# A change to a kernel

A Trainium2 kernel in raw Bass. Each change is traced through the code before it is run; then its result is given, and at the end why.

## The inputs

From the reference program:

~~~python
kernel_name = 'mk_xattn_ffn_d1_seqx_r2_65e051'
~~~

The reference program's inputs, by name, type and shape:

~~~text
x: float32 [32, 256, 512]
ctx_1024: float32 [32, 256, 512]
L0_xattn_Wt: float32 [256, 256]
L0_xattn_Wp: float32 [256, 256]
L0_xattn_Wg: float32 [256, 256]
L0_xattn_Wz: float32 [8, 32, 32]
L0_xattn_gamma: float32 [256]
L0_xattn_beta: float32 [256]
L0_ffn_w_gate: float32 [1408, 512]
L0_ffn_w_up: float32 [1408, 512]
L0_ffn_w_down: float32 [512, 1408]
~~~

## The kernel

This version passes the check below. Parts that the changes do not touch are left out, as marked.

~~~python
from contextlib import ExitStack
import concourse.bass as bass
from concourse import mybir
P = 128
F32 = mybir.dt.float32
F16 = mybir.dt.float16
F32R = mybir.dt.float32r
U32 = mybir.dt.uint32
ALU = mybir.AluOpType
ACT = mybir.ActivationFunctionType
AX_X = mybir.AxisListType.X
RMAX = bass.bass_isa.ReduceOp.max
BLK = 16
EPS = 1e-5
SCALE = 0.125
SIXTH = 1.0 / 6.0
TINY = 1e-12
EXPONENT = 0x7F800000
SNAP = 1.5 * 2.0 ** 22
SNAP_BELOW = 1.0 - 2.0 ** -22
XS = 2.0 ** 8
QS = 2.0 ** 10
def at_least(eng, sem, n):
    if isinstance(n, int) and n <= 0:
        return
    eng.wait_ge(sem, n)
def wait_apart(eng, always, sem, n):
    eng.wait_ge(always, 1)
    eng.wait_ge(sem, n)
def build(nc, x, ctx_in, Wt, Wp, Wg, Wz, gamma, beta, w_gate, w_up, w_down, out):
    NB, C, D = x.shape
    H = w_gate.shape[0]
    G = Wz.shape[0]
    CG = C // G
    HT = C // P
    NT = NB * HT
    KD = D // P
    KH = H // P
    GROUPS = 4
    GW = H // GROUPS
    XB, HB = D // BLK, H // BLK
    SETS = [(0, 4), (4, 4), (8, 3)]
    assert HT == 2 and KD == 4 and KH == 11 and GW <= 512 and GW % BLK == 0 and CG == 32
    WCOLS = KD * H
    WCH = WCOLS // H
    HALF = WCOLS // 2
    PARTS = ((0, 0), (0, 1), (1, 0))
    with ExitStack() as stack:
        def sb(name, shape, dt=F32):
            return stack.enter_context(nc.sbuf_tensor(name, shape, dt))
        def psum(name, shape, dt=F32):
            return stack.enter_context(nc.psum_tensor(name, shape, dt))
        def sem(name):
            return stack.enter_context(nc.semaphore(name))
        pairs = psum("pairs", [P, 2, 2, 512])
        tbank = psum("tbank", [P, 2, 4, P])
        obank = psum("obank", [P, D])
        ubank = psum("ubank", [P, D])
        ident = sb("ident", [P, P])
        minus_ident = sb("minus_ident", [P, P], F16)
        gmean = sb("gmean", [P, P])
        minus_half = sb("minus_half", [P, 2])
        eps_col = sb("eps_col", [P, 2])
        snap_minus = sb("snap_minus", [P, 1])
        gb = sb("gb", [P, 2, HT])
        early = sb("early", [P, 2 * GW + 2 * D])
        w_nat = early[:, 0:3 * HT * C].rearrange("p (n h c) -> p n h c", n=3, h=HT)
        wz_bd = sb("wz_bd", [P, HT, P])
        wzT = sb("wzT", [P, HT, P])
        wpT, wgT, wuT = ([sb(f"{n}_{part}", [P, HT, C], F32R) for part in ("hi", "lo")] for n in ("wpT", "wgT", "wuT"))
        w1 = [[sb(f"w_{n}_{part}", [P, KD, H], F16) for part in ("hi", "lo")] for n in ("gate", "up")]
        w2_parts = sb("w2_parts", [P, 2, KH, D], F16)
        w2 = [w2_parts[:, part] for part in range(2)]
        up_staged = w2_parts[:].rearrange("p a k n -> p (a k n)").bitcast(F32)
        raw = sb("raw", [P, 3, HALF])
        w_rinv = sb("w_rinv", [P, WCOLS // BLK])
        w_scale = [sb(f"w_scale{n}", [P, WCOLS // BLK]) for n in range(2)]
        w_max = sb("w_max", [P, 3, 2])
        w_pow = sb("w_pow", [P, 3, 2])
        w_unit = sb("w_unit", [P, 3])
# ... lines 81 to 106 left out
        xT = [[sb(f"xT{s}_{part}", [P, KD, P], F16) for part in ("hi", "lo")] for s in range(2)]
        silu = early[:, 0:2 * GW].rearrange("p (a b) -> p a b", a=2)
        h = sb("h", [P, H])
        hm = sb("hm", [P, H])
        hq = sb("hq", [P, H])
        h_amax = sb("h_amax", [P, HB])
        h_scale = sb("h_scale", [P, HB])
        h_rinv = sb("h_rinv", [P, HB])
        h_unit = sb("h_unit", [P, HB])
        h_row = sb("h_row", [P, 2])
        h_pow = sb("h_pow", [P, 2])
        o_unit = sb("o_unit", [P, 2])
        hT_parts = sb("hT_parts", [P, 2, KH, P], F16)
        hT = [hT_parts[:, part] for part in range(2)]
        o_sb = early[:, 2 * GW:].rearrange("p (a b) -> p a b", a=2)
        wy = (early[:, 0:H], h[:, :], hq[:, :])
        wm = (hm[:, :], hT_parts[:].rearrange("p a k n -> p (a k n)").bitcast(F32))
        consts_made = sem("consts_made")
        ident_made = sem("ident_made")
        diag_zeroed = sem("diag_zeroed")
        vectors_loaded = sem("vectors_loaded")
        attw_loaded = sem("attw_loaded")
        diag_loaded = sem("diag_loaded")
        raw_loaded = [sem(f"raw_loaded{f}") for f in range(6)]
        minus_made = sem("minus_made")
        attw_in_psum = sem("attw_in_psum")
        attw_copied = sem("attw_copied")
        w_amax_done = sem("w_amax_done")
        w_rowmax_done = sem("w_rowmax_done")
        w_allmax_done = sem("w_allmax_done")
        w_scale_done = sem("w_scale_done")
        w_rinv_done = sem("w_rinv_done")
        w_small = sem("w_small")
        w_unit_done = sem("w_unit_done")
        w_y_done = sem("w_y_done")
        w_exp_done = sem("w_exp_done")
        w_snap_done = sem("w_snap_done")
        w_t_done = sem("w_t_done")
        w_r_done = sem("w_r_done")
        w_q_done = sem("w_q_done")
        w_turned = sem("w_turned")
        w_hi_done = sem("w_hi_done")
# ... lines 149 to 168 left out
        pg_summed = sem("pg_summed")
# ... lines 170 to 225 left out
        def blocks(ap):
            return ap.rearrange("p (b e) -> p b e", e=BLK)
        def over_block(ap):
            n = ap.shape[1]
            return ap.unsqueeze(2).to_broadcast([P, n, BLK])
# ... lines 231 to 239 left out
                    for k0, nk in SETS:
                        cols = [r * H + (k0 + k) * P for k in range(nk)]
                        weight_sets.append((m, cols, r,
                                            [w2[part][:, k0:k0 + nk, r * P:(r + 1) * P] for part in range(2)]))
        sets_of_half = sum(1 for m, cols, *_ in weight_sets if m * WCOLS + cols[0] < HALF)
        def staged_half(f):
            return up_staged[:, (f - 2) * HALF:(f - 1) * HALF] if f in (2, 3) else raw[:, (0, 1, 0, 0, 2, 0)[f], :]
        def staged(m, col, width):
            return staged_half(2 * m + col // HALF)[:, col % HALF:col % HALF + width]
        def sets_of_chunk(n):
            return [(k, m, cols, dst) for k, (m, cols, chunk, dst) in enumerate(weight_sets) if WCH * m + chunk == n]
        PHASES = 3 * WCH + 1
        FINAL = sets_of_chunk(3 * WCH - 1)
        assert len(FINAL) == 3
        def rest_bank(k):
            return obank if k >= FINAL[0][0] else pairs[:, 1, k % 2, :]
        block = stack.enter_context(nc.Block())
        @block.sync
        def _(sp):
            def load_x(b):
                at_least(sp, q_norm, HT * b)
                at_least(sp, xc_ready, HT * b)
                sp.dma_start(x_in[:], x_dram[b]).then_inc(x_loaded, 16)
            def load_ctx(b):
                at_least(sp, c_ready, HT * b)
                at_least(sp, xc_ready, HT * b)
                sp.dma_start(c_in[:], c_dram[b]).then_inc(c_loaded, 16)
            def load_raw(f):
                m, n = divmod(f, 2)
                dst = staged_half(f)
                if m == 2:
                    sp.dma_start(dst.rearrange("p (r k) -> p r k", k=H),
                                 raw_dram[m][:, 2 * n:2 * n + 2, :]).then_inc(raw_loaded[f], 16)
                else:
                    r, rest = divmod(HALF, D)
                    whole = dst[:, 0:r * D] if n == 0 else dst[:, rest:]
                    part = dst[:, r * D:] if n == 0 else dst[:, 0:rest]
# ... lines 277 to 279 left out
            def store(j, s):
                sp.wait_ge(o_ready, j + 1)
                sp.dma_start(o_dram[j], o_sb[:, s, :]).then_inc(o_written[s], 16)
            load_x(0)
            with nc.allow_non_contiguous_dma("512 numbers"):
                for n, w in enumerate((gamma, beta)):
                    sp.dma_start(gb[:, n, :], w.rearrange("(h p) -> p h", p=P)).then_inc(vectors_loaded, 16)
            for f in range(5):
                load_raw(f)
# ... lines 289 to 292 left out
            def body(i):
                ahead = not isinstance(i, int) or i + 2 < NB
                for s in range(HT):
                    j = HT * i + s
                    if ahead and s == 0:
                        load_x(i + 2)
                    if ahead and s == 1:
                        load_ctx(i + 2)
                    if not isinstance(j, int) or j > 0:
                        store(j - 1, 1 - s)
# ... lines 303 to 311 left out
        def _(pe):
            def scores(t, s, pair):
                pe.wait_ge(q_ready, (t - s) + HT)
                for n, (wT, src, done) in enumerate(((wpT, q_parts, p_done), (wgT, c_parts, g_done),
                                                     (wuT, c_parts, u_done))):
                    if n == 1:
                        pe.wait_ge(c_ready, (t - s) + HT)
                    if n == 2:
                        at_least(pe, u_copied, t)
                        at_least(pe, w_ready, t)
                    dst = ubank[:, :] if n == 2 else pairs[:, pair, n, :]
                    for k in range(HT):
                        for wpart, part in PARTS:
                            mm = pe.matmul(dst, wT[wpart][:, k, s * P:(s + 1) * P], src[part][:, k, :],
                                           start=(k == 0 and wpart == 0 and part == 0), stop=(k == HT - 1 and wpart == 1))
                    mm.then_inc(done, 1)
            def group_means(t):
                pe.wait_ge(u_copied, t + 1)
                pe.wait_ge(pg_summed, t + 1)
                pe.wait_ge(rowst_ready, t + 1)
                pe.matmul(ubank[:, 0:3], gmean[:, :], rowst[:, :], start=True, stop=True).then_inc(grp_done, 1)
            def group_spread(t):
                pe.wait_ge(sq_steps, 2 * t + 2)
                pe.wait_ge(grp_copied, t + 1)
                pe.matmul(ubank[:, 4:5], gmean[:, :], att[:, 1:2], start=True, stop=True).then_inc(spread_done, 1)
            def turn_x(t, bank):
                pe.wait_ge(xq_ready, t + 1)
                for k in range(KD):
                    mm = pe.transpose(bank[:, k * P:(k + 1) * P], xq[:, k * P:(k + 1) * P], ident[:, :])
                mm.then_inc(x_turned, 1)
            def turn_h(j, r):
                pe.wait_ge(hq_ready, 3 * j + r + 1)
                k0, nk = SETS[r]
                for k in range(nk):
                    mm = pe.transpose(tbank[:, (r + 1) % 2, k, :], hq[:, (k0 + k) * P:(k0 + k + 1) * P], ident[:, :])
                mm.then_inc(h_turned, 1)
            def hidden(j, s, c):
                pair = (s + 1 + c) % 2
                for k in range(KD):
                    for part, wpart in PARTS:
                        for n in range(2):
                            mm = pe.matmul(pairs[:, pair, n, 0:GW], xT[s][part][:, k, :],
                                           w1[n][wpart][:, k, c * GW:(c + 1) * GW],
                                           start=(k == 0 and part == 0 and wpart == 0), stop=(k == KD - 1 and part == 1))
                mm.then_inc(gu_done, 1)
            def output(j):
                at_least(pe, o_ready, j)
                for r, (k0, nk) in enumerate(SETS):
                    pe.wait_ge(h_lo_done, 3 * j + r + 1)
                    for k in range(k0, k0 + nk):
                        for part, wpart in PARTS:
                            mm = pe.matmul(obank[:, :], hT[part][:, k, :], w2[wpart][:, k, :],
                                           start=(k == 0 and part == 0 and wpart == 0), stop=(k == KH - 1 and part == 1))
                mm.then_inc(o_done, 1)
            def turn_weights(weight_set):
                k, m, cols, _ = weight_set
                pe.wait_ge(w_q_done, WCH * m + weight_sets[k][2] + 1)
                at_least(pe, w_hi_done, k - 1)
                for c, col in enumerate(cols):
                    mm = pe.transpose(tbank[:, k % 2, c, :], staged(m, col, P), ident[:, :])
                mm.then_inc(w_turned, 1)
            def turn_weights_again(weight_set):
                k, m, cols, _ = weight_set
                at_least(pe, w_lo_done, k if weight_set in FINAL else k - 1)
                for c, col in enumerate(cols):
                    pe.matmul(rest_bank(k)[:, c * P:(c + 1) * P], staged(m, col, P), ident[:, :],
                              start=(c == 0), stop=False)
            def rest_of_weights(weight_set):
                k, _, cols, dst = weight_set
                pe.wait_ge(w_hi_done, k + 1)
                pe.matmul(rest_bank(k)[:, 0:len(cols) * P].rearrange("p (c n) -> p c n", n=P), minus_ident[:, :], dst[0],
                          start=False, stop=True).then_inc(w_rest_done, 1)
            pe.wait_ge(ident_made, 2)
            pe.wait_ge(attw_loaded, 48)
            for n in range(2):
                for k in range(HT):
                    for s in range(HT):
                        mm = pe.transpose(tbank[:, n, k * HT + s, :], w_nat[:, 1 + n, s, k * P:(k + 1) * P], ident[:, :])
                mm.then_inc(attw_in_psum, 1)
            pe.wait_ge(diag_loaded, 16 * G)
            for s in range(HT):
                mm = pe.transpose(obank[:, s * P:(s + 1) * P], wz_bd[:, s, :], ident[:, :])
            mm.then_inc(attw_in_psum, 1)
            pe.wait_ge(attw_copied, 3)
            pe.wait_ge(attw_split, 1)
            for k in range(HT):
                for s in range(HT):
                    mm = pe.matmul(tbank[:, 0, k * HT + s, :], w_nat[:, 0, s, k * P:(k + 1) * P], wzT[:, s, :],
                                   start=True, stop=True)
            mm.then_inc(attw_in_psum, 1)
            pe.wait_ge(attw_split, 3)
            pe.wait_ge(consts_made, 1)
            pe.wait_ge(minus_made, 1)
            for n in range(PHASES):
                sets = sets_of_chunk(n - 2)
                for one, before in zip(sets + [None], [None] + sets):
                    if one:
                        turn_weights(one)
                    if before:
                        rest_of_weights(before)
                    if one:
                        turn_weights_again(one)
                t, step = divmod(n - 1, 6)
                if step == 0 and 0 <= t < HT:
                    at_least(pe, pg_summed, t)
                    scores(t, t, 0)
                    group_means(t)
                if step == 1 and t < HT:
                    group_spread(t)
                if n == 7:
                    turn_x(0, obank)
            def body(i):
                more = not isinstance(i, int) or i + 1 < NB
                for s in range(HT):
                    j = HT * i + s
                    first = isinstance(j, int) and j == 0
                    if more:
                        at_least(pe, h_done, GROUPS * (j - 1) + 3)
                        if first:
                            pe.wait_ge(pg_summed, 2)
                        scores(j + 2, s, s)
                    pe.wait_ge(x_lo_done, j + 1)
                    if first:
                        pe.wait_ge(w_lo_done, FINAL[0][0])
                    for c in range(GROUPS):
                        if c == 1 and more:
                            pe.wait_ge(pg_summed, j + 3)
                        else:
                            at_least(pe, h_done, GROUPS * j + (c - 1 if c else 0))
                        hidden(j, s, c)
                        if first:
                            a, b, last = FINAL
                            for step, one in (((turn_weights, a), (turn_weights, b), (turn_weights_again, a)),
                                              ((rest_of_weights, a),),
                                              ((turn_weights, last), (turn_weights_again, b), (rest_of_weights, b)),
                                              ((turn_weights_again, last), (rest_of_weights, last)))[c]:
                                step(one)
                        if c > 0 and not first:
                            if c != 2:
                                at_least(pe, h_lo_done, 3 * (j - 1) + (c - 2 if c == 3 else 0))
                            turn_h(j - 1, c - 1)
                        if c == 1 and more:
                            group_means(j + 2)
                        if c == 2 and more:
                            group_spread(j + 2)
                    if not first:
# ... lines 458 to 473 left out
        def _(act):
            def copy_p(t, pair):
                act.wait_ge(p_done, t + 1)
                at_least(act, pg_summed, t)
                nc.scalar.copy(p_sb[:, :], pairs[:, pair, 0, :]).then_inc(p_copied, 1)
            def copy_u(t):
                act.wait_ge(u_done, t + 1)
                at_least(act, u_stats, t)
                at_least(act, v_ready, t)
                nc.scalar.copy(u_sb[:, :], ubank[:, :]).then_inc(u_copied, 1)
            def affine(t):
                act.wait_ge(aff_steps, 8 * t + 8)
                at_least(act, x1_ready, t)
                nc.scalar.activation(v_sb[:, :], u_sb[:, :], ACT.Identity, bias=att[:, 10:11],
                                     scale=att[:, 8:9]).then_inc(v_ready, 1)
            def split_hi(dst, bank, n, turned, count, done):
                act.wait_ge(turned, count)
                nc.scalar.copy(dst, tbank[:, bank, 0:n, :]).then_inc(done, 1)
            def ctx_hi(b):
                act.wait_ge(c_loaded, 16 * b + 16)
                at_least(act, u_done, HT * b)
                nc.scalar.copy(c_parts[0][:, :, :], c_in[:, :, :]).then_inc(c_hi_done, 1)
            def q_hi(b):
                act.wait_ge(q_norm, HT * b + HT)
                at_least(act, p_done, HT * b)
                nc.scalar.copy(q_parts[0][:, :, :], q[:, :, :]).then_inc(q_hi_done, 1)
            def snap(buf, exp_done, count, done):
                act.wait_ge(exp_done, count)
                nc.scalar.activation(buf, buf, ACT.Relu, bias=snap_minus[:, :], scale=SNAP).then_inc(done, 1)
            def weights_hi(weight_set):
                k, _, cols, dst = weight_set
                split_hi(dst[0], k % 2, len(cols), w_turned, k + 1, w_hi_done)
            def weights_lo(weight_set):
                k, _, cols, dst = weight_set
                act.wait_ge(w_rest_done, k + 1)
                nc.scalar.copy(dst[1], rest_bank(k)[:, 0:len(cols) * P].rearrange("p (c n) -> p c n",
                                                                                 n=P)).then_inc(w_lo_done, 1)
            act.wait_ge(diag_zeroed, 1)
            for g in range(G):
                r = (g % (P // CG)) * CG
                act.dma_start(wz_bd[r:r + CG, g // (P // CG), r:r + CG], Wz[g]).then_inc(diag_loaded, 16)
            for n, w in enumerate((Wt, Wp, Wg)):
                act.dma_start(w_nat[:, n], w.rearrange("(h p) c -> p h c", p=P)).then_inc(attw_loaded, 16)
            act.dma_start(c_in[:], c_dram[0]).then_inc(c_loaded, 16)
            act.wait_ge(ident_made, 2)
            nc.scalar.activation(minus_ident[:, :], ident[:, :], ACT.Identity, scale=-1.0).then_inc(minus_made, 1)
            for n, (dst, src) in enumerate(((wpT[0], tbank[:, 0]), (wgT[0], tbank[:, 1]), (wzT, obank), (wuT[0], tbank[:, 0]))):
                act.wait_ge(attw_in_psum, n + 1)
                nc.scalar.copy(dst[:, :, :].rearrange("p a b -> p (a b)"),
                               obank[:, 0:HT * P] if n == 2 else src.rearrange("p a b -> p (a b)")).then_inc(attw_copied, 1)
                if n == 1:
                    ctx_hi(0)
            q_hi(0)
            act.wait_ge(consts_made, 1)
            for n in range(PHASES):
                if n < 3 * WCH:
                    snap(wm[n % 2], w_exp_done, n + 1, w_snap_done)
                sets = sets_of_chunk(n - 2)
                for one, before in zip(sets + [None], [None] + sets):
                    if one:
                        weights_hi(one)
                    if before:
                        weights_lo(before)
                t, step = divmod(n - 1, 6)
                if 0 <= t < HT:
                    if step == 0:
                        copy_p(t, 0)
                        copy_u(t)
                    if step == 2:
                        affine(t)
                if n == 5:
                    snap(xm[:, :], x_exp_done, 1, x_snap_done)
                if n == 7:
                    act.wait_ge(x_turned, 1)
                    nc.scalar.copy(xT[0][0][:, :, :].rearrange("p k n -> p (k n)"), obank[:, :]).then_inc(x_hi_done, 1)
                    ctx_hi(1)
                if n == 9:
                    q_hi(1)
            def body(i):
                ahead = not isinstance(i, int) or i + 2 < NB
                more = not isinstance(i, int) or i + 1 < NB
                for s in range(HT):
                    j = HT * i + s
                    first = isinstance(j, int) and j == 0
                    if more:
                        copy_p(j + 2, s)
                    if not first:
                        snap(hm[:, :], h_exp_done, j, h_snap_done)
                    if more:
                        copy_u(j + 2)
                    if ahead and s == 1:
                        ctx_hi(i + 2)
                    for c in range(GROUPS):
                        act.wait_ge(gu_done, GROUPS * j + c + 1)
                        at_least(act, h_done, GROUPS * j + c - 1)
                        if first and c == 0:
                            act.wait_ge(w_q_done, 3 * WCH)
                        nc.scalar.activation(silu[:, c % 2, :], pairs[:, (s + 1 + c) % 2, 0, 0:GW], ACT.Silu,
                                             scale=w_unit[:, 0:1]).then_inc(silu_done, 1)
                        if first:
                            for one in (FINAL[0:2], (), FINAL[2:], ())[c]:
                                weights_hi(one)
                            for one in ((), FINAL[0:1], FINAL[1:2], FINAL[2:])[c]:
                                weights_lo(one)
                        if c == 0 and ahead and s == 1:
                            q_hi(i + 2)
                        if c > 0 and not first:
                            k0, nk = SETS[c - 1]
                            split_hi(hT[0][:, k0:k0 + nk, :], c % 2, nk, h_turned, 3 * (j - 1) + c, h_hi_done)
                        if c == 2 and (more or s == 0):
                            snap(xm[:, :], x_exp_done, j + 2, x_snap_done)
                        if c == 2 and more:
                            affine(j + 2)
                    if more or s == 0:
# ... lines 588 to 597 left out
        def _(dve):
            def to_y(y, src, rinv, done):
                nc.vector.scalar_tensor_tensor(out=blocks(y), in0=blocks(src), scalar=SNAP_BELOW, in1=over_block(rinv),
                                               op0=ALU.mult, op1=ALU.mult).then_inc(done, 1)
            def power(m, y, done):
                nc.vector.tensor_scalar(m.bitcast(U32), y.bitcast(U32), EXPONENT, None, ALU.bitwise_and).then_inc(done, 1)
            def snap_add(y, m, done):
                nc.vector.scalar_tensor_tensor(out=y, in0=m, scalar=SNAP, in1=y, op0=ALU.add, op1=ALU.add).then_inc(done, 1)
            def snap_back(y, m, done):
                nc.vector.scalar_tensor_tensor(out=y, in0=m, scalar=SNAP, in1=y, op0=ALU.add,
                                               op1=ALU.subtract).then_inc(done, 1)
            def to_q(q_out, y, scale, factor, done):
                nc.vector.scalar_tensor_tensor(out=blocks(q_out), in0=blocks(y), scalar=-factor, in1=over_block(scale),
                                               op0=ALU.mult, op1=ALU.mult).then_inc(done, 1)
            def block_max(dst, src, done):
                nc.vector.tensor_reduce(dst, blocks(src), AX_X, ALU.max, apply_absolute_value=True).then_inc(done, 1)
            def fp4_scale(dst, amax, done):
                nc.vector.tensor_scalar(dst, amax, SIXTH, TINY, ALU.mult, ALU.max).then_inc(done, 1)
            def split_lo(dst, hi, bank, n, hi_done, count, done):
                dve.wait_ge(hi_done, count)
                nc.vector.tensor_tensor(dst, tbank[:, bank, 0:n, :], hi, ALU.subtract).then_inc(done, 1)
            def ln1(b):
                dve.wait_ge(x_loaded, 16 * b + 16)
                for s in range(HT):
                    nc.vector.bn_stats(ln1_st[:, s, :], x_in[:, s, :]).then_inc(ln1_stats, 16 // HT)
                for s in range(HT):
                    wait_apart(dve, vectors_loaded, ln1_stats, 16 * b + 16)
                    nc.vector.bn_aggr(ln1_mv[:, s, :], ln1_st[:, s, :]).then_inc(ln1_mean, 1)
            def normalise1(b):
                dve.wait_ge(ln1_rstd, b + 1)
                at_least(dve, q_ready, HT * b)
                for s in range(HT):
                    nc.vector.tensor_scalar(q[:, s, :], x_in[:, s, :], ln1_mv[:, s, 0:1], ln1_rs[:, s, 1:2],
                                            ALU.subtract, ALU.mult).then_inc(q_norm, 1)
            def sum_pg(t, pair):
                at_least(dve, grp_done, t)
                at_least(dve, sq_steps, 2 * t)
                dve.wait_ge(p_copied, t + 1)
                dve.wait_ge(g_done, t + 1)
                nc.vector.scalar_tensor_tensor(out=p_sb[:, :], in0=pairs[:, pair, 1, :], scalar=1.0, in1=p_sb[:, :],
                                               op0=ALU.mult, op1=ALU.mult, accum_out=rowst[:, 0:1]).then_inc(pg_summed, 1)
            def u_moments(t):
                dve.wait_ge(u_copied, t + 1)
                nc.vector.bn_stats(u_st[:, :], u_sb[:, :]).then_inc(u_stats, 1)
            def u_mean(t):
                wait_apart(dve, vectors_loaded, u_stats, t + 1)
                nc.vector.bn_aggr(rowst[:, 1:3], u_st[:, :]).then_inc(rowst_ready, 1)
            def copy_group(t):
                dve.wait_ge(grp_done, t + 1)
                at_least(dve, aff_steps, 8 * t)
                nc.vector.tensor_copy(grp[:, :], ubank[:, 0:3]).then_inc(grp_copied, 1)
            def variance(t):
                dve.wait_ge(spread_done, t + 1)
                dve.wait_ge(aff_steps, 8 * t + 2)
                nc.vector.scalar_tensor_tensor(out=att[:, 11:12], in0=ubank[:, 4:5], scalar=grp[:, 2:3], in1=att[:, 3:4],
                                               op0=ALU.add, op1=ALU.mult).then_inc(w_ready, 1)
            def residual(t, s):
                dve.wait_ge(v_ready, t + 1)
                dve.wait_ge(xc_ready, t + 1)
                at_least(dve, o_ready, t - 3)
                nc.vector.tensor_tensor(x1[:, t % 4, :], v_sb[:, :], xc[:, s, :], ALU.add).then_inc(x1_ready, 1)
            def x1_moments(t):
                wait_apart(dve, vectors_loaded, x1_ready, t + 1)
                nc.vector.bn_stats(ln2_st[:, :], x1[:, t % 4, :]).then_inc(ln2_stats, 1)
            def x1_mean(t):
                wait_apart(dve, vectors_loaded, ln2_stats, t + 1)
                nc.vector.bn_aggr(ln2_mv[:, :], ln2_st[:, :]).then_inc(ln2_mean, 1)
            def normalise2(t):
                dve.wait_ge(ln2_rstd, t + 1)
                at_least(dve, xq_ready, t)
                nc.vector.tensor_scalar(xn[:, :], x1[:, t % 4, :], ln2_mv[:, 0:1], ln2_rs[:, 1:2],
                                        ALU.subtract, ALU.mult).then_inc(xn_ready, 1)
            def x_first(t):
                dve.wait_ge(xn_ready, t + 1)
                block_max(x_amax[:, :], xn[:, :], x_amax_done)
            def x_scales(t):
                dve.wait_ge(x_amax_done, t + 1)
                fp4_scale(x_scale[:, :], x_amax[:, :], x_scale_done)
                dve.wait_ge(x_scale_done, t + 1)
                nc.vector.reciprocal(x_rinv[:, :], x_scale[:, :]).then_inc(x_rinv_done, 1)
            def x_y(t):
                dve.wait_ge(x_rinv_done, t + 1)
                to_y(xn[:, :], xn[:, :], x_rinv[:, :], x_y_done)
            def x_power(t):
                dve.wait_ge(x_y_done, t + 1)
                power(xm[:, :], xn[:, :], x_exp_done)
            def x_finish(t):
                dve.wait_ge(x_snap_done, t + 1)
                snap_add(xn[:, :], xm[:, :], x_t_done)
                dve.wait_ge(x_t_done, t + 1)
                snap_back(xn[:, :], xm[:, :], x_r_done)
                dve.wait_ge(x_r_done, t + 1)
                at_least(dve, x_turned, t)
                to_q(xq[:, :], xn[:, :], x_scale[:, :], XS, xq_ready)
            def h_first(j):
                dve.wait_ge(h_done, GROUPS * j + GROUPS)
                block_max(h_amax[:, :], h[:, :], h_amax_done)
            def h_scales(j, s):
                dve.wait_ge(h_amax_done, j + 1)
                fp4_scale(h_scale[:, :], h_amax[:, :], h_scale_done)
                nc.vector.tensor_reduce(h_row[:, 0:1], h_amax[:, :], AX_X, ALU.max).then_inc(h_row_done, 1)
                dve.wait_ge(h_scale_done, j + 1)
                nc.vector.reciprocal(h_rinv[:, :], h_scale[:, :]).then_inc(h_rinv_done, 1)
                dve.wait_ge(h_row_done, j + 1)
                fp4_scale(h_row[:, 1:2], h_row[:, 0:1], h_rowscale_done)
            def h_units(j, s):
                dve.wait_ge(h_rowscale_done, j + 1)
                power(h_pow[:, 0:1], h_row[:, 1:2], h_pow_done)
                dve.wait_ge(h_pow_done, j + 1)
                nc.vector.reciprocal(h_pow[:, 1:2], h_pow[:, 0:1]).then_inc(h_inv_done, 1)
                nc.vector.tensor_scalar(o_unit[:, s:s + 1], h_pow[:, 0:1], w_unit[:, 2:3], None,
                                        ALU.mult).then_inc(o_unit_done, 1)
                dve.wait_ge(h_inv_done, j + 1)
                nc.vector.tensor_scalar(h_unit[:, :], h_scale[:, :], h_pow[:, 1:2], QS, ALU.mult,
                                        ALU.mult).then_inc(h_unit_done, 1)
            def h_y(j):
                dve.wait_ge(h_rinv_done, j + 1)
                to_y(h[:, :], h[:, :], h_rinv[:, :], h_y_done)
            def h_power(j):
                dve.wait_ge(h_y_done, j + 1)
                power(hm[:, :], h[:, :], h_exp_done)
            def h_snap_add(j):
                dve.wait_ge(h_snap_done, j + 1)
                snap_add(h[:, :], hm[:, :], h_t_done)
            def h_snap_back(j):
                dve.wait_ge(h_t_done, j + 1)
                snap_back(h[:, :], hm[:, :], h_r_done)
            def h_finish(j):
                dve.wait_ge(h_r_done, j + 1)
                dve.wait_ge(h_unit_done, j + 1)
                for r, (k0, nk) in enumerate(SETS):
                    at_least(dve, h_turned, 3 * (j - 1) + r + 1)
                    a, b = k0 * P, (k0 + nk) * P
                    to_q(hq[:, a:b], h[:, a:b], h_unit[:, a // BLK:b // BLK], 1.0, hq_ready)
            def gated(j, s, c):
                dve.wait_ge(silu_done, GROUPS * j + c + 1)
                if c == 0 and isinstance(j, int) and j == 0:
                    dve.wait_ge(w_q_done, 3 * WCH)
                if c == 0:
                    at_least(dve, hq_ready, 3 * j)
                nc.vector.scalar_tensor_tensor(out=h[:, c * GW:(c + 1) * GW], in0=pairs[:, (s + 1 + c) % 2, 1, 0:GW],
                                               scalar=w_unit[:, 1:2], in1=silu[:, c % 2, :], op0=ALU.mult,
                                               op1=ALU.mult).then_inc(h_done, 1)
            def emit(j, s, written):
                dve.wait_ge(o_done, j + 1)
                dve.wait_ge(o_unit_done, j + 1)
                at_least(dve, o_written[s], written)
                nc.vector.scalar_tensor_tensor(out=o_sb[:, s, :], in0=obank[:, :], scalar=o_unit[:, s:s + 1],
                                               in1=x1[:, (j + 4) % 4, :], op0=ALU.mult, op1=ALU.add).then_inc(o_ready, 1)
            def weight_scales(m):
                at_least(dve, w_y_done, WCH * m)
                at_least(dve, w_q_done, WCH * (m - 1))
                for n in range(WCH):
                    if n % 2 == 0:
                        f = 2 * m + n // 2
                        dve.wait_ge(raw_loaded[f], 16 if m == 2 else 32)
                    block_max(w_rinv[:, n * HB:(n + 1) * HB], staged(m, n * H, H), w_amax_done)
                dve.wait_ge(w_amax_done, WCH * m + WCH)
                fp4_scale(w_scale[m % 2][:, :], w_rinv[:, :], w_scale_done)
                dve.wait_ge(w_scale_done, m + 1)
                nc.vector.tensor_reduce(w_max[:, m, 0:1], w_scale[m % 2][:, :], AX_X, ALU.max).then_inc(w_rowmax_done, 1)
                nc.vector.reciprocal(w_rinv[:, :], w_scale[m % 2][:, :]).then_inc(w_rinv_done, 1)
                dve.wait_ge(w_rinv_done, m + 1)
            def weight_unit(m):
                dve.wait_ge(w_allmax_done, m + 1)
                power(w_pow[:, m, 0:1], w_max[:, m, 1:2], w_small)
                dve.wait_ge(w_small, 3 * m + 1)
                nc.vector.reciprocal(w_pow[:, m, 1:2], w_pow[:, m, 0:1]).then_inc(w_small, 1)
                nc.vector.tensor_scalar(w_unit[:, m:m + 1], w_pow[:, m, 0:1], 1.0 / (QS * (QS if m == 2 else XS)), None,
                                        ALU.mult).then_inc(w_unit_done, 1)
                dve.wait_ge(w_small, 3 * m + 2)
                nc.vector.tensor_scalar(w_scale[m % 2][:, :], w_scale[m % 2][:, :], w_pow[:, m, 1:2], -QS, ALU.mult,
                                        ALU.mult).then_inc(w_small, 1)
            def weight_start(n):
                m, c = divmod(n, WCH)
                at_least(dve, w_q_done, n - 2)
                at_least(dve, w_r_done, n - 1)
                if n == 0:
                    dve.wait_ge(attw_in_psum, 4)
                to_y(wy[n % 3], staged(m, c * H, H), w_rinv[:, c * HB:(c + 1) * HB], w_y_done)
                dve.wait_ge(w_y_done, n + 1)
                power(wm[n % 2], wy[n % 3], w_exp_done)
            def weight_finish(n):
                y, mm = wy[n % 3], wm[n % 2]
                dve.wait_ge(w_snap_done, n + 1)
                snap_add(y, mm, w_t_done)
                dve.wait_ge(w_t_done, n + 1)
                snap_back(y, mm, w_r_done)
            dve.wait_ge(vectors_loaded, 32)
            ln1(0)
            normalise1(0)
            weight_scales(0)
            for n, (parts, count) in enumerate(((wpT, 1), (wgT, 2), (wuT, 4))):
                dve.wait_ge(attw_copied, count)
                nc.vector.tensor_tensor(parts[1][:, :, :].rearrange("p a b -> p (a b)"),
                                        tbank[:, n % 2].rearrange("p a b -> p (a b)"),
                                        parts[0][:, :, :].bitcast(F32).rearrange("p a b -> p (a b)"),
                                        ALU.subtract).then_inc(attw_split, 1)
            for n in range(PHASES):
                if n < 3 * WCH:
                    weight_start(n)
                if 1 <= n <= 3 * WCH:
                    weight_finish(n - 1)
                if n % WCH == 0 and n < 3 * WCH:
                    weight_unit(n // WCH)
                t, step = divmod(n - 1, 6)
                if n == 6:
                    x_finish(0)
                if n == 8:
                    dve.wait_ge(x_hi_done, 1)
                    nc.vector.tensor_tensor(xT[0][1][:, :, :].rearrange("p k n -> p (k n)"), obank[:, :],
                                            xT[0][0][:, :, :].rearrange("p k n -> p (k n)"),
                                            ALU.subtract).then_inc(x_lo_done, 1)
                    ln1(1)
                if n == 9:
                    normalise1(1)
                if 0 <= t < HT:
                    if step == 0:
                        sum_pg(t, 0)
                        u_moments(t)
                        u_mean(t)
                    if step == 1:
                        copy_group(t)
                    if step == 2:
                        variance(t)
                    if step == 3:
                        residual(t, t)
                        x1_moments(t)
# ... lines 826 to 907 left out
        def _(pool):
            nc.gpsimd.memset(wz_bd[:], 0.0).then_inc(diag_zeroed, 1)
            nc.gpsimd.memset(ident[:], 0.0).then_inc(ident_made, 1)
            pool.wait_ge(ident_made, 1)
# ... lines 912 to 922 left out
            pool.wait_ge(consts_made, 1)
            pool.wait_ge(vectors_loaded, 32)
            def inverse_root(dst, var_eps, n, count, eps_done, done):
                pool.wait_ge(eps_done, count)
                nc.gpsimd.tensor_tensor(dst, var_eps, minus_half[:, 0:n], ALU.pow).then_inc(done, 1)
            def ln1(b):
                pool.wait_ge(ln1_mean, HT * b + HT)
                nc.gpsimd.tensor_tensor(ln1_rs[:, :, 0], ln1_mv[:, :, 1], eps_col[:, :], ALU.add).then_inc(ln1_eps, 1)
                at_least(pool, q_norm, HT * b)
                inverse_root(ln1_rs[:, :, 1], ln1_rs[:, :, 0], HT, b + 1, ln1_eps, ln1_rstd)
            def add_ctx(b):
                pool.wait_ge(x_loaded, 16 * b + 16)
                pool.wait_ge(c_loaded, 16 * b + 16)
                at_least(pool, x1_ready, HT * b)
                for s in range(HT):
                    nc.gpsimd.tensor_tensor(xc[:, s, :], x_in[:, s, :], c_in[:, s, :], ALU.add).then_inc(xc_ready, 1)
            def ctx_lo(b):
                pool.wait_ge(c_hi_done, b + 1)
                for s in range(HT):
                    nc.gpsimd.tensor_tensor(c_parts[1][:, s, :], c_in[:, s, :], c_parts[0][:, s, :].bitcast(F32),
                                            ALU.subtract).then_inc(c_ready, 1)
            def q_lo(b):
                pool.wait_ge(q_hi_done, b + 1)
                for s in range(HT):
                    nc.gpsimd.tensor_tensor(q_parts[1][:, s, :], q[:, s, :], q_parts[0][:, s, :].bitcast(F32),
                                            ALU.subtract).then_inc(q_ready, 1)
            def columns(t, s):
                pool.wait_ge(grp_copied, t + 1)
                at_least(pool, w_ready, t)
                at_least(pool, v_ready, t)
                nc.gpsimd.tensor_tensor(att[:, 0:1], rowst[:, 1:2], grp[:, 1:2], ALU.subtract).then_inc(sq_steps, 1)
                nc.gpsimd.tensor_scalar(att[:, 2:3], grp[:, 0:1], SCALE * CG, None, ALU.mult).then_inc(aff_steps, 1)
                pool.wait_ge(sq_steps, 2 * t + 1)
                nc.gpsimd.tensor_tensor(att[:, 1:2], att[:, 0:1], att[:, 0:1], ALU.mult).then_inc(sq_steps, 1)
                pool.wait_ge(aff_steps, 8 * t + 1)
                nc.gpsimd.tensor_tensor(att[:, 3:4], att[:, 2:3], att[:, 2:3], ALU.mult).then_inc(aff_steps, 1)
                nc.gpsimd.tensor_tensor(att[:, 4:5], att[:, 2:3], gb[:, 0, s:s + 1], ALU.mult).then_inc(aff_steps, 1)
# ... lines 960 to 970 left out
            def root2(t):
                pool.wait_ge(ln2_mean, t + 1)
                nc.gpsimd.tensor_tensor(ln2_rs[:, 0:1], ln2_mv[:, 1:2], eps_col[:, 0:1], ALU.add).then_inc(ln2_eps, 1)
                inverse_root(ln2_rs[:, 1:2], ln2_rs[:, 0:1], 1, t + 1, ln2_eps, ln2_rstd)
            def all_max(m):
                pool.wait_ge(w_rowmax_done, m + 1)
                nc.gpsimd.partition_all_reduce(w_max[:, m, 1:2], w_max[:, m, 0:1], P, RMAX).then_inc(w_allmax_done, 1)
            def weight_q(n):
                m, c = divmod(n, WCH)
                pool.wait_ge(w_small, 3 * m + 3)
                pool.wait_ge(w_r_done, n + 1)
                nc.gpsimd.tensor_tensor(staged(m, c * H, H).rearrange("p (b e) -> p b e", e=BLK),
                                        wy[n % 3].rearrange("p (b e) -> p b e", e=BLK),
                                        over_block(w_scale[m % 2][:, c * HB:(c + 1) * HB]),
                                        ALU.mult).then_inc(w_q_done, 1)
            ln1(0)
            ctx_lo(0)
            q_lo(0)
            for n in range(PHASES):
                if n % WCH == 0 and n < 3 * WCH:
                    all_max(n // WCH)
                if n >= 1:
                    weight_q(n - 1)
                t, step = divmod(n - 1, 6)
                if n == 1:
                    add_ctx(0)
                if n == 9:
                    ctx_lo(1)
                    ln1(1)
                if 0 <= t < HT:
                    if step == 1:
                        columns(t, t)
                    if step == 2:
                        columns_affine(t, t)
                    if step == 3:
                        root2(t)
                if n == 10:
                    q_lo(1)
                if n == 11:
                    add_ctx(1)
            def body(i):
                ahead = not isinstance(i, int) or i + 2 < NB
                for s in range(HT):
                    t = HT * i + s + 2
# ... lines 1015 to 1028 left out
_INS = ["x", "ctx_1024", "L0_xattn_Wt", "L0_xattn_Wp", "L0_xattn_Wg", "L0_xattn_Wz", "L0_xattn_gamma",
        "L0_xattn_beta", "L0_ffn_w_gate", "L0_ffn_w_up", "L0_ffn_w_down"]
def kernel(**inputs):
# ... lines 1032 to 1037 left out
    for name in _INS:
        a = _np.ascontiguousarray(inputs[name])
        arrays[f"in_{name}"] = a
        args.append(nc.dram_tensor(f"in_{name}", a.shape, _mybir.dt.from_np(a.dtype), kind="ExternalInput").ap())
    out = nc.dram_tensor("out_0", arrays["in_x"].shape, _mybir.dt.float32, kind="ExternalOutput").ap()
# ... lines 1043 to 1046 left out
~~~

## The check

Each version is built for the chip and then run in the instruction-level simulator with its race detector on. The run must end, and the outputs must be finite and agree with the reference within bounds. A version can fail by a data race, a semaphore race, a deadlock, NaN or inf, wrong values, a read of memory that it has not written, or a refusal by the build. The simulator fills memory that was never written with NaN and refuses most reads of bytes that still belong to an earlier tile.

## Change 1, to the kernel above

~~~diff
--- before.py
+++ after.py
@@ -65,6 +65,7 @@
         gb = sb("gb", [P, 2, HT])
         early = sb("early", [P, 2 * GW + 2 * D])
         w_nat = early[:, 0:3 * HT * C].rearrange("p (n h c) -> p n h c", n=3, h=HT)
+        wz_nat = early[:, 3 * HT * C:3 * HT * C + HT * CG].rearrange("p (h c) -> p h c", h=HT)
         wz_bd = sb("wz_bd", [P, HT, P])
         wzT = sb("wzT", [P, HT, P])
         wpT, wgT, wuT = ([sb(f"{n}_{part}", [P, HT, C], F32R) for part in ("hi", "lo")] for n in ("wpT", "wgT", "wuT"))
@@ -119,14 +120,14 @@
         hT_parts = sb("hT_parts", [P, 2, KH, P], F16)
         hT = [hT_parts[:, part] for part in range(2)]
         o_sb = early[:, 2 * GW:].rearrange("p (a b) -> p a b", a=2)
-        wy = (early[:, 0:H], h[:, :], hq[:, :])
+        wy = (h[:, :], early[:, 0:H], hq[:, :])
         wm = (hm[:, :], hT_parts[:].rearrange("p a k n -> p (a k n)").bitcast(F32))
         consts_made = sem("consts_made")
         ident_made = sem("ident_made")
         diag_zeroed = sem("diag_zeroed")
         vectors_loaded = sem("vectors_loaded")
         attw_loaded = sem("attw_loaded")
-        diag_loaded = sem("diag_loaded")
+        diag_made = sem("diag_made")
         raw_loaded = [sem(f"raw_loaded{f}") for f in range(6)]
         minus_made = sem("minus_made")
         attw_in_psum = sem("attw_in_psum")
@@ -382,13 +383,13 @@
                 pe.matmul(rest_bank(k)[:, 0:len(cols) * P].rearrange("p (c n) -> p c n", n=P), minus_ident[:, :], dst[0],
                           start=False, stop=True).then_inc(w_rest_done, 1)
             pe.wait_ge(ident_made, 2)
-            pe.wait_ge(attw_loaded, 48)
+            pe.wait_ge(attw_loaded, 64)
             for n in range(2):
                 for k in range(HT):
                     for s in range(HT):
                         mm = pe.transpose(tbank[:, n, k * HT + s, :], w_nat[:, 1 + n, s, k * P:(k + 1) * P], ident[:, :])
                 mm.then_inc(attw_in_psum, 1)
-            pe.wait_ge(diag_loaded, 16 * G)
+            pe.wait_ge(diag_made, P // CG)
             for s in range(HT):
                 mm = pe.transpose(obank[:, s * P:(s + 1) * P], wz_bd[:, s, :], ident[:, :])
             mm.then_inc(attw_in_psum, 1)
@@ -403,6 +404,10 @@
             pe.wait_ge(consts_made, 1)
             pe.wait_ge(minus_made, 1)
             for n in range(PHASES):
+                t, step = divmod(n - 1, 6)
+                if step == 0 and 0 <= t <= HT:
+                    at_least(pe, pg_summed, t)
+                    scores(t, t % HT, 0)
                 sets = sets_of_chunk(n - 2)
                 for one, before in zip(sets + [None], [None] + sets):
                     if one:
@@ -411,10 +416,7 @@
                         rest_of_weights(before)
                     if one:
                         turn_weights_again(one)
-                t, step = divmod(n - 1, 6)
                 if step == 0 and 0 <= t < HT:
-                    at_least(pe, pg_summed, t)
-                    scores(t, t, 0)
                     group_means(t)
                 if step == 1 and t < HT:
                     group_spread(t)
@@ -427,9 +429,8 @@
                     first = isinstance(j, int) and j == 0
                     if more:
                         at_least(pe, h_done, GROUPS * (j - 1) + 3)
-                        if first:
-                            pe.wait_ge(pg_summed, 2)
-                        scores(j + 2, s, s)
+                        if not first:
+                            scores(j + 2, s, s)
                     pe.wait_ge(x_lo_done, j + 1)
                     if first:
                         pe.wait_ge(w_lo_done, FINAL[0][0])
@@ -508,12 +509,9 @@
                 act.wait_ge(w_rest_done, k + 1)
                 nc.scalar.copy(dst[1], rest_bank(k)[:, 0:len(cols) * P].rearrange("p (c n) -> p c n",
                                                                                  n=P)).then_inc(w_lo_done, 1)
-            act.wait_ge(diag_zeroed, 1)
-            for g in range(G):
-                r = (g % (P // CG)) * CG
-                act.dma_start(wz_bd[r:r + CG, g // (P // CG), r:r + CG], Wz[g]).then_inc(diag_loaded, 16)
             for n, w in enumerate((Wt, Wp, Wg)):
                 act.dma_start(w_nat[:, n], w.rearrange("(h p) c -> p h c", p=P)).then_inc(attw_loaded, 16)
+            act.dma_start(wz_nat, Wz.rearrange("(h g) o c -> (g o) h c", h=HT)).then_inc(attw_loaded, 16)
             act.dma_start(c_in[:], c_dram[0]).then_inc(c_loaded, 16)
             act.wait_ge(ident_made, 2)
             nc.scalar.activation(minus_ident[:, :], ident[:, :], ACT.Identity, scale=-1.0).then_inc(minus_made, 1)
@@ -528,19 +526,18 @@
             for n in range(PHASES):
                 if n < 3 * WCH:
                     snap(wm[n % 2], w_exp_done, n + 1, w_snap_done)
+                t, step = divmod(n - 1, 6)
+                if step == 0 and 0 <= t <= HT:
+                    copy_p(t, 0)
+                    copy_u(t)
                 sets = sets_of_chunk(n - 2)
                 for one, before in zip(sets + [None], [None] + sets):
                     if one:
                         weights_hi(one)
                     if before:
                         weights_lo(before)
-                t, step = divmod(n - 1, 6)
-                if 0 <= t < HT:
-                    if step == 0:
-                        copy_p(t, 0)
-                        copy_u(t)
-                    if step == 2:
-                        affine(t)
+                if step == 2 and 0 <= t < HT:
+                    affine(t)
                 if n == 5:
                     snap(xm[:, :], x_exp_done, 1, x_snap_done)
                 if n == 7:
@@ -555,11 +552,11 @@
                 for s in range(HT):
                     j = HT * i + s
                     first = isinstance(j, int) and j == 0
-                    if more:
+                    if more and not first:
                         copy_p(j + 2, s)
                     if not first:
                         snap(hm[:, :], h_exp_done, j, h_snap_done)
-                    if more:
+                    if more and not first:
                         copy_u(j + 2)
                     if ahead and s == 1:
                         ctx_hi(i + 2)
@@ -768,38 +765,46 @@
                 dve.wait_ge(w_small, 3 * m + 2)
                 nc.vector.tensor_scalar(w_scale[m % 2][:, :], w_scale[m % 2][:, :], w_pow[:, m, 1:2], -QS, ALU.mult,
                                         ALU.mult).then_inc(w_small, 1)
-            def weight_start(n):
+            def weight_steps(n):
                 m, c = divmod(n, WCH)
-                at_least(dve, w_q_done, n - 2)
-                at_least(dve, w_r_done, n - 1)
-                if n == 0:
-                    dve.wait_ge(attw_in_psum, 4)
-                to_y(wy[n % 3], staged(m, c * H, H), w_rinv[:, c * HB:(c + 1) * HB], w_y_done)
-                dve.wait_ge(w_y_done, n + 1)
-                power(wm[n % 2], wy[n % 3], w_exp_done)
-            def weight_finish(n):
-                y, mm = wy[n % 3], wm[n % 2]
-                dve.wait_ge(w_snap_done, n + 1)
-                snap_add(y, mm, w_t_done)
-                dve.wait_ge(w_t_done, n + 1)
-                snap_back(y, mm, w_r_done)
-            dve.wait_ge(vectors_loaded, 32)
-            ln1(0)
-            normalise1(0)
-            weight_scales(0)
-            for n, (parts, count) in enumerate(((wpT, 1), (wgT, 2), (wuT, 4))):
+                start, finish = n < 3 * WCH, n > 0
+                if start:
+                    at_least(dve, w_q_done, n - 2)
+                    if n == 1:
+                        dve.wait_ge(attw_in_psum, 4)
+                    to_y(wy[n % 3], staged(m, c * H, H), w_rinv[:, c * HB:(c + 1) * HB], w_y_done)
+                if finish:
+                    dve.wait_ge(w_snap_done, n)
+                    snap_add(wy[(n - 1) % 3], wm[(n - 1) % 2], w_t_done)
+                if start:
+                    dve.wait_ge(w_y_done, n + 1)
+                    at_least(dve, w_r_done, n - 1)
+                    power(wm[n % 2], wy[n % 3], w_exp_done)
+                if finish:
+                    dve.wait_ge(w_t_done, n)
+                    snap_back(wy[(n - 1) % 3], wm[(n - 1) % 2], w_r_done)
+            def attention_lo(n, parts, count):
                 dve.wait_ge(attw_copied, count)
                 nc.vector.tensor_tensor(parts[1][:, :, :].rearrange("p a b -> p (a b)"),
                                         tbank[:, n % 2].rearrange("p a b -> p (a b)"),
                                         parts[0][:, :, :].bitcast(F32).rearrange("p a b -> p (a b)"),
                                         ALU.subtract).then_inc(attw_split, 1)
+            dve.wait_ge(vectors_loaded, 32)
+            ln1(0)
+            normalise1(0)
+            dve.wait_ge(diag_zeroed, 1)
+            dve.wait_ge(attw_loaded, 64)
+            for r in range(0, P, CG):
+                nc.vector.tensor_copy(wz_bd[r:r + CG, :, r:r + CG], wz_nat[r:r + CG]).then_inc(diag_made, 1)
+            weight_scales(0)
+            attention_lo(0, wpT, 1)
+            attention_lo(1, wgT, 2)
             for n in range(PHASES):
-                if n < 3 * WCH:
-                    weight_start(n)
-                if 1 <= n <= 3 * WCH:
-                    weight_finish(n - 1)
+                weight_steps(n)
                 if n % WCH == 0 and n < 3 * WCH:
                     weight_unit(n // WCH)
+                if n == 0:
+                    attention_lo(2, wuT, 4)
                 t, step = divmod(n - 1, 6)
                 if n == 6:
                     x_finish(0)
@@ -989,6 +994,8 @@
             for n in range(PHASES):
                 if n % WCH == 0 and n < 3 * WCH:
                     all_max(n // WCH)
+                if n == 9:
+                    ln1(1)
                 if n >= 1:
                     weight_q(n - 1)
                 t, step = divmod(n - 1, 6)
@@ -996,7 +1003,6 @@
                     add_ctx(0)
                 if n == 9:
                     ctx_lo(1)
-                    ln1(1)
                 if 0 <= t < HT:
                     if step == 1:
                         columns(t, t)
~~~

### Trace

1. The diff, in order.
 - `wz_nat` is a new view of `early`, columns 1536 to 1599.
 - `wy` swaps: chunks 0, 3, 6, 9 use `h`, and chunks 1, 4, 7, 10 use `early[:, 0:H]`.
 - `diag_loaded` becomes `diag_made`.
 - PE waits for `attw_loaded` 64 and `diag_made` 4.
 - PE phase loop: `scores(t, t % HT, 0)` moves ahead of the weight sets, with `0 <= t <= HT`. It writes `pairs[:, 0]` and `ubank`.
 - PE body: `scores(j + 2, s, s)` and the `pg_summed` 2 wait are dropped for `first`.
 - ACT: eight small DMAs become one into `wz_nat`. `copy_p`/`copy_u` move, with `t <= HT`, and are skipped for `first`.
 - DVE: four copies into `wz_bd`, `weight_steps` replaces start/finish, and the `wuT` low split moves into phase 0.
 - Pool: `ln1(1)` moves ahead of `weight_q(8)`.

2. Sizes. The assertions give D = 512, H = 1408, HT = 2, C = 256 and GW = 352. `early` holds 2*352 + 1024 = 1728 columns and `w_nat` takes 1536, so `wz_nat` ends at 1600, inside. `wy[1]` covers 0 to 1407 and misses `wz_nat`.

3. Is the block diagonal the same? The old code put `Wz[g]` at rows (g%4)*32, half g//4. `"(h g) o c -> (g o) h c"` with h = 2 gives index h*4 + g, the same placement. The copy has shapes [32, 2, 32] on both sides, with partition starts 0, 32, 64 and 96. DVE waits `diag_zeroed` 1 for the memset and `attw_loaded` 64, the full total of four DMAs, which matches the Trainium skill's DMA page: only the full increment means landed. PE waits `diag_made` 4 = P // CG. This closes.

4. Does `wy[1]` overwrite `w_nat` while PE reads it? Chunk 1 is the first to write `early`, and `if n == 1: dve.wait_ge(attw_in_psum, 4)` follows the last `w_nat` matmul. Chunk 0 writes `h`, which has no earlier user. Closed.

5. Does the moved `wuT` split cause a cycle? The fourth PE group needs `attw_copied` 3 and `attw_split` 1; the latter comes from `attention_lo(0, ...)` ahead of the loop. ACT then makes copy 4 and `q_hi(0)`, and Pool passes `q_lo(0)` to reach `all_max(0)`, so `weight_unit(0)` finishes and `attention_lo(2, ...)` raises the count to 3. PE waits `attw_split` 3 before it reuses `tbank`. Closed.

6. `weight_steps`, by hand.
 - n = 0: `to_y` into `h`, wait `w_y_done` 1, `power` into `wm[0]`.
 - n = 1: `to_y` into `early`, wait `w_snap_done` 1, `snap_add` on chunk 0, wait `w_y_done` 2, `power` into `wm[1]`, wait `w_t_done` 1, `snap_back`.
 - n = 5: `w_q_done` 3 frees `wy[2]` from chunk 2. `w_r_done` 4 stands before `power` writes `wm[1]`, last read by chunk 3's `snap_back`. Safe.
 - n = 12: `start` is false; `w_snap_done` 12 comes from ACT's snap at n = 11. Safe.
 ACT's snap n - 1 heads its own phase n - 1 and does not need `power(n)`, so no cycle arises there.

7. Pool `ln1(1)` at n = 9 waits `ln1_mean` 4, produced by DVE in phase 8. DVE first waits for the count of `weight_q(8)` itself, `w_q_done` 9, at phase 11. No cycle.

8. Moved scores at n = 1 and n = 7. At n = 1, t = 0, and no set exists for chunk -1. At n = 7, t = 1: `pg_summed` 1, `u_copied` 1 and `w_ready` 1 (DVE phase 3) are all reachable. The weight rests go to `pairs[:, 1, k % 2]`, other banks than `pairs[:, 0]`. ACT `copy_p(1)` waits `p_done` 2, and `copy_u(1)` needs `u_stats` 1 and `v_ready` 1, the latter from `affine(0)` at n = 3. Fine.

9. Does the prologue really issue t = 2, which replaces what the body drops? The condition is `t, step = divmod(n - 1, 6)` with `step == 0 and 0 <= t <= HT`. For t = 2, n - 1 = 12, so n = 13. WCH = WCOLS // H = KD = 4 and `PHASES = 3 * WCH + 1` = 13, so `range(PHASES)` ends at n = 12. There `divmod(11, 6)` is (1, 5). The value t = 2 is never reached, on PE or on ACT.

10. Is 13 the right value of PHASES? The other users agree: `weight_q(n - 1)` runs for chunks 0 to 11, snaps stop at n < 12, and sets reach chunk 10, leaving FINAL (chunk 11) to the first body trip. The widened upper bound `<= HT` therefore has no effect.

11. The count in the first body trip, i = 0, j = 0, `first` true. That trip must have an integer i, since the FINAL weight work hangs on `first`. `more` holds: the prologue already treats batches 0 and 1, so NB is at least 2.
 - PE: `if not first: scores(j + 2, s, s)` skips `scores(2, 0, 0)`. `p_done`, `g_done` and `u_done` stay at 2. `hidden(0, 0, 0)` can run. At c = 1 it meets `pe.wait_ge(pg_summed, j + 3)`, a wait for 3.
 - ACT: `if more and not first: copy_p(j + 2, s)` is skipped, so `p_copied` stays at 2. ACT then needs `gu_done` 2 at c = 1, which comes from PE's blocked `hidden(0, 0, 1)`.
 - DVE: `sum_pg` is the sole printed incrementer of `pg_summed`. For t = 2 it waits `p_copied` 3 and `g_done` 3. `g_done` 3 can come only from `scores`, whose next call is j = 1 in PE's program, behind the blocked wait.
 DVE's body lines are left out, but wherever they call `sum_pg(2, ...)` it cannot pass, and any further increment needs `p_copied` or `g_done` at least 3.

12. Could an omitted line supply the missing call? The omitted PE and ACT lines are unchanged, and the old code issued `scores(2)` in the body's first trip. A second issue elsewhere would have given a count of one too many in the old code, where `copy_p(j + 2)` expects `p_done` t + 1. So none exists.

13. Forecast. The storage swap, the diagonal build, the reordered weight steps and the Pool move all close. The certain fault is the scores for t = 2: removed from the first body trip and placed under a condition that first holds at n = 13, one past the last phase. PE should stop at `pg_summed` ≥ 3, with ACT behind `gu_done` 2 and DVE without `g_done` 3. This holds on every schedule, before any output is finished. No earlier race was found in the printed prologue.

Verdict before the run: it deadlocks (chance of passing: 3 in 100).

### Result

The version deadlocked.

~~~text
DeadlockException: Deadlock detected!
simulate(): machine quiescent with 42 timeline(s) still parked — deadlock:
  core 0 I-2342: parked on SemWait { wait: SyncWait { sync_type: semaphore, id: 178, ant_name: Some("gu_done"), wait_mode: sem_ge_imm, wait_value: Some(2), wait_reg: None }, receive_overhead_ns: 8 }
  core 0 I-2949: parked on SemWait { wait: SyncWait { sync_type: semaphore, id: 148, ant_name: Some("p_copied"), wait_mode: sem_ge_imm, wait_value: Some(3), wait_reg: None }, receive_overhead_ns: 11 }
  core 0 I-3950: parked on SemWait { wait: SyncWait { sync_type: semaphore, id: 154, ant_name: Some("grp_copied"), wait_mode: sem_ge_imm, wait_value: Some(3), wait_reg: None }, receive_overhead_ns: 8 }
  core 0 I-654: parked on SemWait { wait: SyncWait { sync_type: semaphore, id: 150, ant_name: Some("pg_summed"), wait_mode: sem_ge_imm, wait_value: Some(3), wait_reg: None }, receive_overhead_ns: 29 }
[cut]
~~~

## Trying a fix

Steps 9 and 11 found this fault. The printed waits are ACT's `gu_done` 2, DVE's `p_copied` 3, Pool's `grp_copied` 3 and PE's `pg_summed` 3; the rest is cut. Tile 2 needs its scores and copies at `n == PHASES - 1`, before the weight sets, on PE and ACT.

~~~diff
--- before.py
+++ after.py
@@ -406,7 +406,10 @@
             for n in range(PHASES):
                 t, step = divmod(n - 1, 6)
-                if step == 0 and 0 <= t <= HT:
+                if step == 0 and 0 <= t < HT:
                     at_least(pe, pg_summed, t)
-                    scores(t, t % HT, 0)
+                    scores(t, t, 0)
+                if n == PHASES - 1:
+                    pe.wait_ge(pg_summed, HT)
+                    scores(HT, 0, 0)
                 sets = sets_of_chunk(n - 2)
                 for one, before in zip(sets + [None], [None] + sets):
@@ -528,7 +531,10 @@
                     snap(wm[n % 2], w_exp_done, n + 1, w_snap_done)
                 t, step = divmod(n - 1, 6)
-                if step == 0 and 0 <= t <= HT:
+                if step == 0 and 0 <= t < HT:
                     copy_p(t, 0)
                     copy_u(t)
+                if n == PHASES - 1:
+                    copy_p(HT, 0)
+                    copy_u(HT)
                 sets = sets_of_chunk(n - 2)
                 for one, before in zip(sets + [None], [None] + sets):
~~~

Phase 12 now raises `p_done`, `g_done` and `u_done` to 3, and ACT's copies let DVE sum tile 2. The inputs come earlier: `c_ready` 4 from Pool phase 9, `q_ready` 4 from phase 10, `w_ready` 2 and `v_ready` 2 from phase 9. Rests use `pairs[:, 1]`, so banks stay apart. The remaining risk is a race in the left-out body lines or one the deadlock hid; the unchanged guards make that unlikely. Chance of passing: 88 in 100.

The patched version passed the check.

The run confirms that the stall is gone and that no second fault showed in the simulator; the patched version was not run on a chip. The patch cures the fault and keeps the early issue of tile 2, with no part of the change given up. The PE and ACT hunks were not tested apart. Restoring the calls in the first body trip would be another place, at the cost of that move. The use of tile 2 by `sum_pg` rests on left-out DVE lines.

## Why change 1 failed

The rule is plain control flow, from the code: a wait needs an increment that some engine can still reach. Before the change the first body trip issued `scores(j + 2, s, s)`, `copy_p(j + 2, s)` and `copy_u(j + 2)` for tile 2, ahead of the waits that count them.

A chip would be harmed too (not run): the waits cannot be satisfied, which the Trainium skill's page on debugging hangs names as a usual cause of a hang.

The trace in hindsight. The forecast of the trace was right. Steps 9 to 11 hold and decided it, and the message bears them out.

The message shows DVE parked on `p_copied` 3, the wait that stands just before the one for `g_done` in `sum_pg`; step 11 had named both.

Steps 11 and 12 rested partly on left-out body lines; the stall settles that no omitted line supplied the call. The closings for the prologue rewrite are supported by the simulator pass of the patched version, for the simulator only.

To carry over. When a call moves from a loop body into a prologue guarded by `divmod` arithmetic, list every n in the range for which the guard holds, and match that list against the calls removed and the counts later waited for.
